# A change to a kernel

A Trainium2 kernel in Tile. Each change is traced through the code before it is run; then its result is given, and at the end why.

## The reference

~~~python
import numpy as np
import jax
import jax.numpy as jnp
def _softmax(x, axis=-1):
    return jax.nn.softmax(x, axis=axis)
def _gelu(x):
    return jax.nn.gelu(x, approximate=True)
def _silu(x):
    return jax.nn.silu(x)
def _sigmoid(x):
    return jax.nn.sigmoid(x)
def _layernorm(x, axis=-1, eps=1e-5):
    m = jnp.mean(x, axis=axis, keepdims=True)
    v = jnp.var(x, axis=axis, keepdims=True)
    return (x - m) / jnp.sqrt(v + eps)
def _scatter_add(tgt, idx, src, axis=0):
    return tgt.at[idx].add(src)
def _segment_sum(src, seg, n):
    return jax.ops.segment_sum(src, seg, n)
kernel_name = 'mk_conv_preact_d2_conv_nchw48_bc757a'
def setup_inputs(seed: int = 0):
    np.random.seed(seed)
    _w = jnp.asarray
    def _rec_inputs():
        import jax
        import jax.numpy as jnp
        _gk = jax.random.key(seed)
        x = -0.0004039 + 1 * jax.random.normal(jax.random.fold_in(_gk, 1), (32, 48, 64, 128), jnp.float32)
        return x
    x = _rec_inputs()
    def _L0_conv_setup():
        import jax, jax.numpy as jnp
        import numpy as np
        B, C, H, W = (32, 48, 64, 128)
        K = 5
        def _conv1d(x, w, b):
            y = jax.lax.conv_general_dilated(x, w, window_strides=(1,), padding=[(2, 2)], dimension_numbers=('NCH', 'OIH', 'NCH'))
            return y + b[None, :, None]
        key = jax.random.key(seed)
        ks = jax.random.split(key, 7)
        s = 0.02
        return {'x': jax.random.normal(ks[0], (B, C, H, W), dtype=jnp.float32), 'down_w': jax.random.normal(ks[1], (C, C, K), dtype=jnp.float32) * s, 'down_b': jax.random.normal(ks[2], (C,), dtype=jnp.float32) * s, 'right_w': jax.random.normal(ks[3], (C, C, K), dtype=jnp.float32) * s, 'right_b': jax.random.normal(ks[4], (C,), dtype=jnp.float32) * s, 'left_w': jax.random.normal(ks[5], (C, C, K), dtype=jnp.float32) * s, 'left_b': jax.random.normal(ks[6], (C,), dtype=jnp.float32) * s}
    _L0_conv_all = _L0_conv_setup()
    _L0_conv_in = {k: v for k, v in _L0_conv_all.items() if k in ('down_w', 'down_b', 'right_w', 'right_b', 'left_w', 'left_b', )}
    del _L0_conv_all
    def _L1_conv_setup():
        import jax, jax.numpy as jnp
        import numpy as np
        B, C, H, W = (32, 48, 64, 128)
        K = 5
        def _conv1d(x, w, b):
            y = jax.lax.conv_general_dilated(x, w, window_strides=(1,), padding=[(2, 2)], dimension_numbers=('NCH', 'OIH', 'NCH'))
            return y + b[None, :, None]
        key = jax.random.key(seed)
        ks = jax.random.split(key, 7)
        s = 0.02
        return {'x': jax.random.normal(ks[0], (B, C, H, W), dtype=jnp.float32), 'down_w': jax.random.normal(ks[1], (C, C, K), dtype=jnp.float32) * s, 'down_b': jax.random.normal(ks[2], (C,), dtype=jnp.float32) * s, 'right_w': jax.random.normal(ks[3], (C, C, K), dtype=jnp.float32) * s, 'right_b': jax.random.normal(ks[4], (C,), dtype=jnp.float32) * s, 'left_w': jax.random.normal(ks[5], (C, C, K), dtype=jnp.float32) * s, 'left_b': jax.random.normal(ks[6], (C,), dtype=jnp.float32) * s}
    _L1_conv_all = _L1_conv_setup()
    _L1_conv_in = {k: v for k, v in _L1_conv_all.items() if k in ('down_w', 'down_b', 'right_w', 'right_b', 'left_w', 'left_b', )}
    del _L1_conv_all
    return {
        "x": x,
        "L0_conv_down_w": _L0_conv_in["down_w"],
        "L0_conv_down_b": _L0_conv_in["down_b"],
        "L0_conv_right_w": _L0_conv_in["right_w"],
        "L0_conv_right_b": _L0_conv_in["right_b"],
        "L0_conv_left_w": _L0_conv_in["left_w"],
        "L0_conv_left_b": _L0_conv_in["left_b"],
        "L1_conv_down_w": _L1_conv_in["down_w"],
        "L1_conv_down_b": _L1_conv_in["down_b"],
        "L1_conv_right_w": _L1_conv_in["right_w"],
        "L1_conv_right_b": _L1_conv_in["right_b"],
        "L1_conv_left_w": _L1_conv_in["left_w"],
        "L1_conv_left_b": _L1_conv_in["left_b"],
    }
def reference(x, L0_conv_down_w, L0_conv_down_b, L0_conv_right_w, L0_conv_right_b, L0_conv_left_w, L0_conv_left_b, L1_conv_down_w, L1_conv_down_b, L1_conv_right_w, L1_conv_right_b, L1_conv_left_w, L1_conv_left_b):
    import jax
    import jax.numpy as jnp
    def _L0_conv_ref(x, down_w, down_b, right_w, right_b, left_w, left_b):
        import jax, jax.numpy as jnp
        import numpy as np
        B, C, H, W = (32, 48, 64, 128)
        K = 5
        def _conv1d(x, w, b):
            y = jax.lax.conv_general_dilated(x, w, window_strides=(1,), padding=[(2, 2)], dimension_numbers=('NCH', 'OIH', 'NCH'))
            return y + b[None, :, None]
        Bb, Cc, Hh, Ww = x.shape
        def step(w, b):
            def f(carry, inp):
                nxt = inp + _conv1d(carry, w, b)
                return (nxt, nxt)
            return f
        xs = jnp.moveaxis(x, 2, 0)
        d0 = xs[0]
        _, d_rest = jax.lax.scan(step(down_w, down_b), d0, xs[1:])
        D = jnp.concatenate([d0[None], d_rest], 0)
        seq = jnp.concatenate([D[Hh - 3::-1], D[Hh - 1:Hh]], 0)
        u0 = D[Hh - 1]
        _, u_rest = jax.lax.scan(step(down_w, down_b), u0, seq)
        U = jnp.concatenate([u0[None], u_rest], 0)[::-1]
        ws = jnp.moveaxis(jnp.moveaxis(U, 0, 2), 3, 0)
        r0 = ws[0]
        _, r_rest = jax.lax.scan(step(right_w, right_b), r0, ws[1:])
        R = jnp.concatenate([r0[None], r_rest], 0)
        l0 = R[Ww - 1]
        _, l_rest = jax.lax.scan(step(left_w, left_b), l0, R[Ww - 2::-1])
        L = jnp.concatenate([l0[None], l_rest], 0)[::-1]
        return jnp.moveaxis(L, 0, 3)
    def _L1_conv_ref(x, down_w, down_b, right_w, right_b, left_w, left_b):
        import jax, jax.numpy as jnp
        import numpy as np
        B, C, H, W = (32, 48, 64, 128)
        K = 5
        def _conv1d(x, w, b):
            y = jax.lax.conv_general_dilated(x, w, window_strides=(1,), padding=[(2, 2)], dimension_numbers=('NCH', 'OIH', 'NCH'))
            return y + b[None, :, None]
        Bb, Cc, Hh, Ww = x.shape
        def step(w, b):
            def f(carry, inp):
                nxt = inp + _conv1d(carry, w, b)
                return (nxt, nxt)
            return f
        xs = jnp.moveaxis(x, 2, 0)
        d0 = xs[0]
        _, d_rest = jax.lax.scan(step(down_w, down_b), d0, xs[1:])
        D = jnp.concatenate([d0[None], d_rest], 0)
        seq = jnp.concatenate([D[Hh - 3::-1], D[Hh - 1:Hh]], 0)
        u0 = D[Hh - 1]
        _, u_rest = jax.lax.scan(step(down_w, down_b), u0, seq)
        U = jnp.concatenate([u0[None], u_rest], 0)[::-1]
        ws = jnp.moveaxis(jnp.moveaxis(U, 0, 2), 3, 0)
        r0 = ws[0]
        _, r_rest = jax.lax.scan(step(right_w, right_b), r0, ws[1:])
        R = jnp.concatenate([r0[None], r_rest], 0)
        l0 = R[Ww - 1]
        _, l_rest = jax.lax.scan(step(left_w, left_b), l0, R[Ww - 2::-1])
        L = jnp.concatenate([l0[None], l_rest], 0)[::-1]
        return jnp.moveaxis(L, 0, 3)
    def _gn(v, G=16, eps=1e-5):
        B_, C_, H_, W_ = v.shape
        g = v.reshape(B_, G, C_ // G, H_, W_)
        m = jnp.mean(g, axis=(2, 3, 4), keepdims=True)
        s = jnp.var(g, axis=(2, 3, 4), keepdims=True)
        return ((g - m) / jnp.sqrt(s + eps)).reshape(v.shape)
    def _ln_c(v, eps=1e-6):
        m = jnp.mean(v, axis=1, keepdims=True)
        s = jnp.var(v, axis=1, keepdims=True)
        return (v - m) / jnp.sqrt(s + eps)
    def _ln_t(v, eps=1e-5):
        m = jnp.mean(v, axis=-1, keepdims=True)
        s = jnp.var(v, axis=-1, keepdims=True)
        return (v - m) / jnp.sqrt(s + eps)
    def _to_tokens(v):
        B_, C_, H_, W_ = v.shape
        return v.reshape(B_, C_, H_ * W_).transpose(0, 2, 1)
    def _from_tokens(t, like):
        B_, C_, H_, W_ = like.shape
        return t.transpose(0, 2, 1).reshape(B_, C_, H_, W_)
    x = x + _L0_conv_ref(_gn(x), L0_conv_down_w, L0_conv_down_b, L0_conv_right_w, L0_conv_right_b, L0_conv_left_w, L0_conv_left_b)
    x = x + _L1_conv_ref(_gn(x), L1_conv_down_w, L1_conv_down_b, L1_conv_right_w, L1_conv_right_b, L1_conv_left_w, L1_conv_left_b)
    return x
~~~

## The kernel

This version passes the check below. Parts that the changes do not touch are left out, as marked.

~~~python
from contextlib import ExitStack
import concourse.bass as bass
import concourse.tile as tile
from concourse import mybir
from concourse._compat import with_exitstack
F32 = mybir.dt.float32
AF = mybir.ActivationFunctionType
ALU = mybir.AluOpType
C = 48
ODD = 64
P = ODD + C
TAPS = 5
GROUPS = 16
GN_EPS = 1e-5
SIDES = (slice(0, C), slice(ODD, ODD + C))
GB = 8
E8 = 8
FULL = 128
NG = E8 * C // FULL
NQ = 4
LOAD = 16
DOWN, RIGHT, LEFT = range(3)
PIECES = (
    (0, 0, 48, 0, 0),
    (1, 0, 48, 0, 48),
    (2, 0, 32, 0, 96),
    (2, 32, 48, 1, 0),
    (3, 0, 48, 1, 16),
# ... lines 29 to 49 left out
    for e, c0, c1, i, p0 in PIECES:
# ... lines 51 to 56 left out
        at, to, n = mine[0]
# ... lines 58 to 66 left out
PHASES = (
# ... lines 68 to 80 left out
JOINED = (8, 9)
# ... lines 82 to 91 left out
):
    nc = tc.nc
    B, _, H, W = x.shape
    NK = W // E8
    NH = H // E8
    KQ = NK // NQ
    WQ = W // NQ
    N = NK * GB
    RUN = KQ * GB
    LINE = E8 * RUN
    UNIT = NH * LINE
    SLOT = 2 * NG * UNIT
    HALF = H // 2
    NGRP = B // GB
    BN = 512
    CHANNEL = H * W * GB
    PAD = 1024
    WEIGHTS = NG * NG * FULL
    PR = C * H // FULL
    NBN = PR * W // BN
# ... lines 112 to 114 left out
    stat_pool = ctx.enter_context(tc.tile_pool(name="stat", bufs=1))
    dram = ctx.enter_context(tc.tile_pool(name="dram", bufs=1, space=bass.MemoryType.DRAM))
    ps_step = ctx.enter_context(
        tc.tile_pool(name="ps_step", bufs=1, space=bass.MemoryType.PSUM)
    )
    ps_rows = ctx.enter_context(
        tc.tile_pool(name="ps_rows", bufs=1, space=bass.MemoryType.PSUM)
    )
    ps_stat = ctx.enter_context(
        tc.tile_pool(name="ps_stat", bufs=1, space=bass.MemoryType.PSUM)
    )
    def const(shape, name):
        return cpool.tile(shape, F32, tag=name, name=name)
    arena = const([FULL, 3 * SLOT + 4 * UNIT], "arena")
    slot = [arena[:, i * SLOT : (i + 1) * SLOT] for i in range(3)]
    stage = arena[:, 3 * SLOT :].rearrange("p (i n) -> p i n", i=4)
    early = const([FULL, 3 * WEIGHTS + NG * N + BN], "early")
# ... lines 132 to 138 left out
    mask_x = const([FULL, FULL], "mask_x")
    maskp = const([FULL, NG, FULL], "maskp")
# ... lines 141 to 145 left out
    junk = early[:, 3 * WEIGHTS + NG * N :]
# ... lines 147 to 151 left out
    source = [
        [
            dram.tile([E8 * NQ, C, UNIT], F32, tag=f"xin{g}", name=f"xin{g}")
            if g
            else dram.tile([C, H, NQ, LINE], F32, tag=f"xin{g}", name=f"xin{g}")
            for g in range(NGRP)
# ... lines 158 to 168 left out
    spill = [
        dram.tile([2 * NG, FULL, UNIT], F32, tag=f"spill{i}", name=f"spill{i}")
# ... lines 171 to 173 left out
    held = {
        (j, half): dram.tile([NG, FULL, UNIT], F32, tag=f"held{j}{half}", name=f"held{j}{half}")
        for j in HELD
        for half in range(2)
    }
    def by_row(t, e, h0, h1):
        t = t.rearrange("c (i q a e n) -> e a c i q n", i=E8, q=NQ, a=NH, e=E8)[e, h0 // E8]
        t = t[:, h0 % E8 : h0 % E8 + h1 - h0]
        return t.rearrange("c i q n -> c (i q) n")
    def whole_row(t, e, h0, h1):
        t = t.rearrange("c (i a e n) -> e a c i n", i=E8, a=NH, e=E8)[e, h0 // E8]
        return t[:, h0 % E8 : h0 % E8 + h1 - h0]
    def x_by_row(t, e, h0, h1):
        t = t.rearrange("(i q) c (a e n) -> e a c i q n", i=E8, a=NH, e=E8)[e, h0 // E8]
# ... lines 188 to 198 stand in the diff
        t = t[q].rearrange("a (i c) (e n) -> e c (a i) n", i=E8, e=E8)
        return t[e, :, h0:h1]
    def by_unit(t, o, j):
        at = [(o * FULL, 0, FULL)]
        if o == NG - 1:
            at = [(6 * C, 0, 2 * C), (5 * C + C // 3, 2 * C, FULL)]
        t = t[j].rearrange("a m n -> m a n")
        return [(t[r : r + p1 - p0], p0, p1) for r, p0, p1 in at]
    def by_line(t):
        return t.rearrange("p (a n) -> p a n", a=NH)
    def x_put(t, r):
        t = t.rearrange("(i q) c (a n) -> i (c a) q n", i=E8, a=NH)[r % E8]
        return t.rearrange("(p r) q n -> r p q n", r=PR // E8)[r // E8]
    def by_col(t, e, j):
        return t.rearrange("c (i q n) -> i q c n", i=E8, q=NQ)[e, j]
    def part_of_rows(t, e, j):
        return t.rearrange("c (i m q n) -> i q c m n", i=E8, q=NQ, n=RUN)[e, j]
    def dma(dst, src, queue=None):
        (queue or nc.sync).dma_start(dst, src)
# ... lines 218 to 235 left out
    coeffs = {}
# ... lines 237 to 244 left out
        for c0, c1, i, p0, at, to, n in WEIGHT_RUNS:
# ... lines 246 to 264 left out
        for e, c0, c1, o, p0 in PIECES:
# ... lines 266 to 268 left out
    def make_masks():
        blocks(mask_x.rearrange("p (g n) -> p g n", g=GROUPS), E8)
        each = mask_in[:, 0]
        blocks(each.rearrange("p (g n) -> p g n", g=GROUPS), C // GROUPS)
        for e, c0, c1, o, p0 in PIECES:
            nc.gpsimd.tensor_copy(maskp[:, o, p0 : p0 + c1 - c0], each[:, c0:c1])
# ... lines 275 to 283 left out
    def stat_tile(shape, name, key):
        return stat_pool.tile(shape, F32, tag=name, name=f"{name}_{key}")
# ... lines 286 to 289 left out
        key = f"r{pair}"
        mv = stat_tile([FULL, NG, 2, GB, 2], "mv_r", key)
        for s, one in enumerate(stats):
            yield from one(mv[:, :, s], slack)
        mv = mv.rearrange("p o s b t -> p o (s b) t")
        mean_p, var_p = mv[:, :, :, 0], mv[:, :, :, 1]
        ps = ps_stat.tile([FULL, 2 * NG + 2, n], F32, tag="ps_stat", name=f"ps_{key}")
        mean, var = ps[:, 2 : 2 + NG], ps[:, 2 + NG :]
# ... lines 298 to 304 left out
        dev, mean_s, var_s, std = (
            half.rearrange("p (g b) -> p g b", g=NG)
            for t in (stats[1].sum, stats[1].dev2)
            for half in t.rearrange("p (t i) q -> t p (i q)", t=2)
        )
# ... lines 310 to 321 left out
        for _ in range(slack):
# ... lines 323 to 333 left out
        for _ in range(slack):
            yield
        scale, offset = (
            stat_pool.tile([FULL, NG, n], F32, tag=f"{t}{key}", name=f"{t}{key}")
            for t in ("scale", "offset")
        )
# ... lines 340 to 350 left out
    def scaling(key, layer, g, averages, slack=0):
        yield from averages(key, slack)
        mean_p, var_p = averages.result
# ... lines 354 to 356 left out
        ps = ps_stat.tile([FULL, 2 + 2 * NG, GB], F32, tag="ps_stat", name=f"ps_{key}")
        both = ps[:, 2:].rearrange("p (o t) b -> p o t b", t=2)
        var, mean = both[:, :, 0], both[:, :, 1]
# ... lines 360 to 366 left out
        scale, offset = (
            stat_pool.tile(
                [FULL, NG, GB], F32, tag=f"{t}{layer}{g % 2}", name=f"{t}{layer}{g}"
            )
            for t in ("scale", "offset")
        )
        coeffs[layer, g] = scale, offset
        dev = spare[:, 0:1]
# ... lines 375 to 401 left out
        for _ in range(slack):
# ... lines 403 to 405 left out
        var_s = small("var")
        nc.vector.tensor_scalar(var_s, var, GN_EPS, None, ALU.add)
        nc.vector.tensor_copy(mean_s, mean)
        std = small("std")
        nc.scalar.activation(std, var_s, AF.Sqrt)
        yield
        yield
        for _ in range(slack):
            yield
        r0 = std
        nc.vector.reciprocal(r0, std)
        t0 = spare
        pool.tensor_tensor(t0, var_s, r0, ALU.mult)
        pool.tensor_tensor(t0, t0, r0, ALU.mult)
        yield
        pool.tensor_scalar(t0, t0, -0.5, 1.5, ALU.mult, ALU.add)
# ... lines 422 to 427 stand in the diff
            self.mv = stat_tile([FULL, 1, GB, 2], "mv_x", key)
            if nv:
                self.st = stat_tile([FULL, nv, NBN * 6], "bn", key)
            if nv < GB:
                self.sum, self.neg, self.dev2 = (
                    stat_tile([FULL, GB, NBN], f"{n}_x", key)[:, nv:] for n in ("sum", "neg", "dev2")
                )
        def take(self, i, nat, b):
            for n in range(nat.shape[-1] // BN):
                at = slice(6 * (i + n), 6 * (i + n + 1))
                nc.vector.bn_stats(self.st[:, b, at], nat[:, b, n * BN : (n + 1) * BN])
        def aggregate(self, b):
            nc.vector.bn_aggr(self.mv[:, 0, b], self.st[:, b])
        def take_others(self, i, nat):
            k = nat.shape[-1] // BN
            for square in (False, True):
                for b in range(self.nv, GB):
                    for n in range(k):
                        at = b - self.nv, slice(i + n, i + n + 1)
                        piece = nat[:, b, n * BN : (n + 1) * BN]
                        if square:
                            nc.scalar.activation(
# ... lines 450 to 452 left out
                                bias=self.neg[:, at[0], at[1]],
                                accum_out=self.dev2[:, at[0], at[1]],
                            )
                        else:
                            nc.scalar.activation(
# ... lines 458 to 460 left out
                                accum_out=self.sum[:, at[0], at[1]],
# ... lines 462 to 465 left out
        def __call__(self, key, slack):
            mv = self.mv
            pool = nc.gpsimd if slack else nc.vector
            yield
            if self.nv < GB:
                n = GB - self.nv
                mean = stat_tile([FULL, GB], "mean_x", key)[:, 0:n]
                nc.vector.tensor_reduce(mean, self.sum, mybir.AxisListType.X, ALU.add)
                nc.vector.tensor_scalar(mean, mean, 1.0 / (NBN * BN), None, ALU.mult)
                nc.vector.tensor_copy(mv[:, 0, self.nv :, 0], mean)
                yield
                dev = self.neg
                pool.tensor_tensor(
                    dev, dev, mean.unsqueeze(2).to_broadcast([FULL, n, NBN]), ALU.add
                )
                pool.tensor_tensor(dev, dev, dev, ALU.mult)
                yield
                pool.tensor_scalar(self.dev2, self.dev2, 1.0 / BN, None, ALU.mult)
                pool.tensor_tensor(dev, dev, self.dev2, ALU.add)
                for _ in range(slack):
                    yield
                var = stat_tile([FULL, GB], "var_x", key)[:, 0:n]
                nc.vector.tensor_reduce(var, dev, mybir.AxisListType.X, ALU.add)
# ... lines 489 to 494 stand in the diff
        def take(self, j, g, nat, b):
            view = nat.rearrange("p (n b) -> p b n", b=GB)
            nc.vector.bn_stats(self.st[:, g * GB + b, 6 * j : 6 * (j + 1)], view[:, b])
        def __call__(self, mv, slack):
            for g in range(NG):
                for b in range(GB):
                    nc.vector.bn_aggr(mv[:, g, b], self.st[:, g * GB + b])
                yield
    class ResultStatsA:
        def __init__(self, key):
            self.key = key
            self.sum, self.neg, self.dev2 = (
                stat_tile([FULL, NG * GB, NQ], n, key) for n in ("sum", "neg", "dev2")
            )
        def take(self, j, g, nat):
            n = UNIT // GB
            view = nat.rearrange("p (n b) -> p b n", b=GB)
            at = slice(g * GB, (g + 1) * GB)
            for b in range(GB):
                i = g * GB + b
                nc.scalar.activation(
                    junk[:, 0:n], view[:, b], AF.Identity, accum_out=self.sum[:, i, j : j + 1]
                )
            nc.scalar.mul(self.neg[:, at, j], self.sum[:, at, j], -1.0 / n)
            for b in range(GB):
                i = g * GB + b
                nc.scalar.activation(
                    junk[:, 0:n],
                    view[:, b],
                    AF.Square,
                    bias=self.neg[:, i, j : j + 1],
                    accum_out=self.dev2[:, i, j : j + 1],
                )
        def __call__(self, mv, slack):
# ... lines 529 to 537 left out
            dev = self.neg
# ... lines 539 to 547 left out
            flat = sums[:, 1].rearrange("p g b -> p (g b)")
# ... lines 549 to 551 left out
    def flat(b):
        return x[b].rearrange("c h w -> (c h w)").rearrange("(p m) -> p m", p=FULL)
    def take_in(g, r0, nat):
        n = nat.shape[-1] // W
        src = x[g * GB : (g + 1) * GB].rearrange("b c h w -> b (c h w)")
        src = src.rearrange("b (p m) -> p b m", p=FULL)
        dma(nat, src[:, :, r0 * W : (r0 + n) * W])
    def permute(nat, r0, perm, engines):
        rows = perm.shape[-1] // (W * GB)
        src = nat.rearrange("p b (r q k e) -> p r q e k b", q=NQ, k=KQ, e=E8)
        dst = perm.rearrange("p (r q e k b) -> p r q e k b", r=rows, q=NQ, e=E8, b=GB)
        for i in range(rows * NQ):
            r, q = divmod(i, NQ)
            eng = engines[i * len(engines) // (rows * NQ)]
            copy = eng.copy if eng is nc.scalar else eng.tensor_copy
            copy(dst[:, r, q], src[:, r0 + r, q])
    def put_out(g, r, perm):
# ... lines 569 to 578 stand in the diff
        first = k
        while first in JOINED:
            first -= 1
        since = k - first
        turned = (since + 1) // 2 % 2 if h < HALF else since % 2
        c = h % HALF // E8
        return HALF // E8 - 1 - c if turned else c
    def rows_at(k, h0, h1):
        places = sorted(place(k, h) for h in range(h0, h1, E8))
        at = places[0] * E8 + h0 % E8
        assert h0 // HALF == (h1 - 1) // HALF and places[-1] - places[0] == len(places) - 1
        return row_views(k)[h0 // HALF][:, :, at : at + h1 - h0]
    def row(k, h):
        return rows_at(k, h, h + 1)[:, :, 0]
    def move_rows(k, h0, h1, to_dram):
        _, layer, g = PHASES[k]
        t = (ups if to_dram else source)[layer][g]
        for h in range(h0, h1, E8):
            end = min(h1, h + E8)
            view = rows_at(k, h, end)
            for o in range(NG):
                for e, c0, c1, p0 in pieces(o):
                    here = view[p0 : p0 + c1 - c0, o]
                    if to_dram and (layer, g) in WHOLE:
                        dma(whole_row(t, e, h, end)[c0:c1], here)
                        continue
                    here = here.rearrange("p h (q n) -> p (h q) n", q=NQ)
# ... lines 606 to 612 stand in the diff
        if turned:
            for h in range(h0, h1, E8):
                take_rows(k, h, h + E8, o)
            return
        view = rows_at(k, h0, h1)
        for e, c0, c1, p0 in pieces(o):
            here = view[p0 : p0 + c1 - c0, o]
            for q in range(NQ):
                dma(
                    here[:, :, q * RUN : (q + 1) * RUN],
                    by_quarter(source[layer][g], e, h0, h1, q)[c0:c1],
                )
    def scale_rows(k, h0, h1, groups=range(NG)):
        _, layer, g = PHASES[k]
        scale, offset = coeffs[layer, g]
        view = rows_at(k, h0, h1).rearrange("p o h (k b) -> p o b (h k)", b=GB)
        for o in groups:
            for b in range(GB):
                args = view[:, o, b], scale[:, o, b : b + 1], offset[:, o, b : b + 1]
                nc.scalar.activation(
                    args[0], args[0], AF.Identity, bias=args[2], scale=args[1]
                )
    def scale_at_once(k, h0, h1, eng, o0=0, o1=NG):
        _, layer, g = PHASES[k]
        view = rows_at(k, h0, h1)[:, o0:o1]
        view = view.rearrange("p o h (k b) -> p o (h k) b", b=GB)
        for t, op in zip(coeffs[layer, g], (ALU.mult, ALU.add)):
            t = t[:, o0:o1].unsqueeze(2).to_broadcast([FULL, o1 - o0, (h1 - h0) * NK, GB])
            eng.tensor_tensor(view, view, t, op)
# ... lines 642 to 644 left out
    def load_unit(k, j, i):
        _, layer, pair = PHASES[k]
# ... lines 647 to 649 left out
        for e, c0, c1, p0 in pieces(o):
# ... lines 651 to 656 left out
        _, layer, pair = PHASES[k]
        o, half = UNITS[i]
        here, there = quarter(k, 0)[:, half, o], spill[2 * layer + pair][i]
# ... lines 660 to 664 left out
        _, layer, pair = PHASES[k]
# ... lines 666 to 677 left out
    def add_residual(k, j, i, nat, eng=nc.gpsimd):
# ... lines 679 to 682 left out
        _, layer, pair = PHASES[k]
        o, half = UNITS[i]
        for there, p0, p1 in by_unit(source[1][2 * pair + half], o, j):
# ... lines 686 to 692 left out
        src = by_image(quarter(k, j)[:, half, o])
# ... lines 694 to 703 left out
        for n, (e, c0, c1, p0) in enumerate(pieces(o)):
# ... lines 705 to 712 left out
        src = held[j, half].rearrange("o p (a b n) -> (o p a) b n", a=NH, b=GB)
        for n, c0, c1, g, p0 in PIECES:
# ... lines 715 to 717 left out
    def step(key, weights, b_at, src, inp, dst, whole, part, turn=lambda t: t):
        ps = [
            ps_step.tile([FULL, 2 * N], F32, tag=f"step{o}", name=f"step{o}_{key}")
            for o in range(NG)
        ]
# ... lines 723 to 746 left out
        _, layer, g = PHASES[k]
# ... lines 748 to 766 left out
        _, layer, g = PHASES[ku]
# ... lines 768 to 790 left out
        _, layer, pair = PHASES[k]
# ... lines 792 to 830 left out
    def at(t, fn, *args):
        agenda.append((t, len(agenda), fn, args))
# ... lines 833 to 838 left out
    def plan_input(g, times, work, lag, nats, perms):
        stats = InputStats(f"x{g}", 0)
        rows = nats[0].shape[-1] // W
        ahead, pieces_of = len(nats), rows * W // BN
        per = rows * W * GB // perms[0].shape[-1]
        for j, t in enumerate(times):
            nat = nats[j % ahead]
            if g > 1:
                at(t - 5.5, take_in, g, rows * j, nat)
            for i in range(per):
                perm, r = perms[i % len(perms)], i * rows // per
                at(t + i * work / per, permute, nat, r, perm, [nc.gpsimd])
                at(t + i * work / per + 4, put_out, g, rows * j + r, perm)
            at(t + lag, stats.take_others, pieces_of * j, nat)
            if g == 1 and j + ahead < len(times):
                at(t + 7, take_in, g, rows * (j + ahead), nat)
        t += work + lag + (0, 2, 4, 4)[g]
        spread(t, scaling(f"x{g}", 0, g, stats, 0), 1)
    def plan_rows(k, t0, prev):
        layer = PHASES[k][1]
# ... lines 859 to 865 stand in the diff
            ahead, scaled = (-54, -43, 0, 11), (-22, -8, 16, 30)
            if not PHASES[k][1]:
                ahead, scaled = (-36, -26, 0, 11), (-18, -8, 16, 30)
        if k in JOINED:
            for i in range(H // E8):
                h, t = i * E8, t0 + 2 * i * E8
                for o in range(NG):
                    at(t - 34 + 2 * o, take_rows, k, h, h + E8, o)
                at(t - 17, scale_rows, k, h, h + E8)
        elif k:
            for i in range(4):
                if PHASES[k][1]:
                    for o in range(NG):
                        t = t0 + ahead[i] - 2 + 3 * o
                        at(t, take_rows, k, i * LOAD, (i + 1) * LOAD, o)
                else:
                    at(t0 + ahead[i], move_rows, k, i * LOAD, (i + 1) * LOAD, False)
                at(t0 + scaled[i], scale_rows, k, i * LOAD, (i + 1) * LOAD)
        following = PHASES[k + 1][0] == "cols"
        for i in range(H // E8):
            h0 = H - E8 * (i + 1)
# ... lines 887 to 900 left out
    def plan_cols(k, t0, prev):
        _, layer, pair = PHASES[k]
        n = 2 * NG
        after = prev == "cols"
# ... lines 905 to 913 left out
        end = left + W - 1
# ... lines 915 to 923 left out
        stats = None
        if layer == 0:
            stats = ResultStatsV(f"r{2 * pair}"), ResultStatsA(f"r{2 * pair + 1}")
        tiles = [stage[:, i] for i in range(4)]
# ... lines 928 to 966 left out
        if final:
            at(end + 4, last_results, k)
# ... lines 969 to 971 left out
    def last_results(k):
        for i, nat in enumerate(last_tiles(k)):
            perm = (*(stage[:, n] for n in range(4)), *spare_tiles)[i]
            add_residual(k, 0, i, nat, nc.vector)
            permute_unit(k, 0, i, perm, (nc.scalar, nc.gpsimd, nc.vector))
            store_result(k, 0, i, perm)
    starts, end = [], 0
    for k, (kind, *_) in enumerate(PHASES):
        n = (H if kind == "rows" else W) - 1
        starts.append(end - 2 * n if k in JOINED else end)
        end = starts[-1] + (2 if k in JOINED else 1) * n + (2 if k + 1 in JOINED else 1) * n
    for k, (kind, layer, _) in enumerate(PHASES):
        (plan_rows if kind == "rows" else plan_cols)(k, starts[k], PHASES[k - 1][0])
# ... lines 985 to 992 stand in the diff
    times = [starts[2] + 7 + 15 * j for j in range(6)]
    plan_input(3, times, 6, 1, nats, tiles[2:4])
    def more_weights(key, layer, way):
        load_weights(key, layer, way)
    at(starts[1] + 20, load_row_masks)
    at(starts[1] + 40, spread_row_masks)
    at(starts[3] + 50, more_weights, "right", 0, RIGHT)
    at(starts[3] + 54, more_weights, "left", 0, LEFT)
    at(starts[5] + 70, more_weights, "down1", 1, DOWN)
    at(starts[6] + 50, more_weights, "right", 1, RIGHT)
    at(starts[6] + 54, more_weights, "left", 1, LEFT)
    def first_group():
        def aside(dst, src):
            dma(dst, src, nc.scalar)
# ... lines 1007 to 1029 stand in the diff
            for j in range(TAPS):
                d, si = divmod(TAPS - 1 - j, 2)
                to = kernel[0:C, j * C : (j + 1) * C]
                dma(to, w[SIDES[si], 0, DOWN, d, SIDES[0]], nc.scalar if j % 2 else nc.sync)
            dma(kernel[0:C, TAPS * C :], bias[0:C].rearrange("c l k -> c (l k)"), nc.scalar)
        def make_ident():
            nc.vector.memset(shift[:, 0 : 2 * (span + FULL)], 0.0)
            for s, (p0, p1) in enumerate(SETS):
                at = s * (span + FULL)
                whole, part = shift[:, at : at + span], shift[:, at + span : at + span + FULL]
                for t, base in ((whole, start), (part, 2 * C - C // 3)):
                    nc.gpsimd.affine_select(
                        t,
                        t,
                        pattern=[[1, t.shape[-1]]],
# ... lines 1045 to 1052 left out
            for s, (p0, p1) in enumerate(SETS):
                at = s * (span + FULL)
                nc.gpsimd.affine_select(
# ... lines 1056 to 1060 left out
                    base=p1 - 1,
                    channel_multiplier=-1,
                )
        def place_kernel(i):
            ps = ps_rows.tile([FULL, BN], F32, tag=f"rows{i}", name=f"rows{i}")
            todo = [(selects(PIECES[0]), zeros, slice(0, NG * FULL + 6))]
            for piece in PIECES:
                e, c0, c1, o, p0 = piece
                if o == i:
                    m = selects(piece)
                    for run in WEIGHT_RUNS:
                        if run[0:4] == (c0, c1, i, p0):
                            _, _, _, _, at, to, n = run
                            todo.append((m, kernel[:, at : at + n], slice(to, to + n)))
                    tail = slice(NG * FULL, NG * FULL + 6)
                    todo.append((m, kernel[:, TAPS * C :], tail))
            for j, (lhs, rhs, to) in enumerate(todo):
# ... lines 1078 to 1110 stand in the diff
            nc.scalar.copy(
                row_views(0)[0][:, o, s * four : (s + 1) * four],
# ... lines 1113 to 1176 stand in the diff
        while agenda and agenda[0][0] <= t:
            _, _, fn, args = agenda.pop(0)
            in_order(fn, *args)
    for k in range(len(PHASES)):
        for units, one in scans(k):
            catch_up(done)
            in_order(one)
            done += units
    catch_up(float("inf"))
_WAYS = ("down", "right", "left")
def _weights(np, inputs):
    w = np.zeros((P, 2, 3, 3, P), np.float32)
    b = np.zeros((P, 2, 3), np.float32)
    for layer in range(2):
        for way, name in enumerate(_WAYS):
            taps = np.asarray(inputs[f"L{layer}_conv_{name}_w"]).transpose(2, 1, 0)
            bias = np.asarray(inputs[f"L{layer}_conv_{name}_b"])
# ... lines 1194 to 1207 left out
def kernel(**inputs):
# ... lines 1209 to 1216 left out
        nc.dram_tensor(name, a.shape, mybir.dt.from_np(a.dtype), kind="ExternalInput").ap()
        for name, a in arrays.items()
    ]
    args.append(nc.dram_tensor("out_0", x.shape, F32, kind="ExternalOutput").ap())
# ... lines 1221 to 1224 left out
~~~

## The check

Each version is built for the chip and then run in the instruction-level simulator with its race detector on. The run must end, and the outputs must be finite and agree with the reference within bounds. A version can fail by a data race, a semaphore race, a deadlock, NaN or inf, wrong values, a read of memory that it has not written, or a refusal by the build. The simulator fills memory that was never written with NaN and refuses most reads of bytes that still belong to an earlier tile. Tile gives a tile its slot at its first write; tiles of one tag take their slots in the order in which the code first writes them, while other ready work may be reordered; a deadlock over slots is found when the kernel is built.

## Change 1, to the kernel above

~~~diff
--- before.py
+++ after.py
@@ -188,11 +188,6 @@
         return t[:, h0 % E8 : h0 % E8 + h1 - h0].rearrange("c i q n -> c (i q) n")
     def x_by_col(t, e, j):
         return t[e * NQ + j]
-    def natural_row(t, e, h0, h1):
-        return t.rearrange("c h q (e n) -> e c (h q) n", e=E8)[e, :, h0 * NQ : h1 * NQ]
-    def natural_put(t, r):
-        t = t.rearrange("c (a i) q n -> i (c a) (q n)", i=E8)[r % E8]
-        return t.rearrange("(p r) n -> r p n", r=PR // E8)[r // E8]
     def natural_col(t, e, j):
         return t.rearrange("c (a i) q n -> i q c a n", i=E8)[e, j]
     def by_quarter(t, e, h0, h1, q):
@@ -422,6 +417,38 @@
         pool.tensor_tensor(scale, r0, t0, ALU.mult)
         pool.tensor_tensor(offset, mean_s, scale, ALU.mult)
         pool.tensor_scalar(offset, offset, -1.0, None, ALU.mult)
+    def first_scaling(stats, masks, masks_out):
+        key = "x0"
+        mean_p, var_p = stats.mv[:, :, 0], stats.mv[:, :, 1]
+        ps = ps_stat.tile([FULL, 2 + 2 * NG, GB], F32, tag="ps_stat", name=f"ps_{key}")
+        var, mean = ps[:, 2 : 2 + NG], ps[:, 2 + NG :]
+        dev, r0 = (stat_tile([FULL, NG, GB], n, key) for n in ("dev", "std"))
+        dev = dev[0:P, 0]
+        def over_sets(to, weights, rhs):
+            nc.tensor.matmul(to, weights[0:P], rhs, start=True, stop=True)
+        over_sets(ps[0:P, 0], masks, mean_p)
+        for o in range(NG):
+            over_sets(mean[:, o], masks_out[:, o], mean_p)
+        scale, offset = (
+            stat_pool.tile([FULL, NG, GB], F32, tag=f"{t}00", name=f"{t}00")
+            for t in ("scale", "offset")
+        )
+        coeffs[0, 0] = scale, offset
+        far = ps[0:P, 1]
+        nc.vector.tensor_tensor(far, mean_p, ps[0:P, 0], ALU.subtract)
+        nc.vector.tensor_tensor(dev, mean_p, ps[0:P, 0], ALU.subtract)
+        nc.vector.tensor_tensor(far, far, dev, ALU.mult)
+        nc.vector.tensor_tensor(dev, far, var_p, ALU.add)
+        for o in range(NG):
+            over_sets(var[:, o], masks_out[:, o], dev)
+        nc.vector.tensor_scalar(var, var, GN_EPS, None, ALU.add)
+        nc.scalar.activation(r0, var, AF.Sqrt)
+        nc.vector.reciprocal(r0, r0)
+        nc.vector.tensor_tensor(var, var, r0, ALU.mult)
+        nc.vector.tensor_tensor(var, var, r0, ALU.mult)
+        nc.vector.tensor_scalar(var, var, -0.5, 1.5, ALU.mult, ALU.add)
+        nc.vector.tensor_tensor(scale, var, r0, ALU.mult)
+        nc.vector.scalar_tensor_tensor(offset, mean, -1.0, scale, ALU.mult, ALU.mult)
     class InputStats:
         def __init__(self, key, nv):
             self.nv = nv
@@ -489,6 +516,46 @@
                 nc.vector.tensor_scalar(mv[:, 0, self.nv :, 1], var, 1.0 / NBN, None, ALU.mult)
                 yield
             self.result = mv[:, :, :, 0], mv[:, :, :, 1]
+    class FirstStats:
+        def __init__(self, n):
+            key = "x0"
+            self.mv = stat_tile([FULL, 1, GB, 2], "mv_x", key)[0:P, 0]
+            self.nv = 6
+            self.st = stat_tile([FULL, self.nv, n * 6], "bn", key)[0:P]
+            part, neg = (stat_tile([FULL, GB, NBN], f"{t}_x", key) for t in ("sum", "neg"))
+            part, neg = (t.rearrange("p b n -> p (b n)")[0:P] for t in (part, neg))
+            m = (GB - self.nv) * n
+            self.part = part[:, 0 : 3 * m].rearrange("p (b i t) -> p b i t", i=n, t=3)
+            self.neg = neg[:, 0:m].rearrange("p (b i) -> p b i", i=n)
+            nc.vector.memset(self.part[:, :, :, 0], float(BN))
+        def take(self, i, nat):
+            for b in range(self.nv):
+                nc.vector.bn_stats(self.st[:, b, 6 * i : 6 * (i + 1)], nat[0:P, b])
+        def take_others(self, i, nat):
+            others = range(GB - self.nv)
+            for b in others:
+                nc.scalar.activation(
+                    junk[0:P],
+                    nat[0:P, self.nv + b],
+                    AF.Identity,
+                    scale=1.0 / BN,
+                    accum_out=self.part[:, b, i, 1:2],
+                )
+            nc.scalar.mul(self.neg[:, :, i], self.part[:, :, i, 1], -1.0)
+            for b in others:
+                nc.scalar.activation(
+                    junk[0:P],
+                    nat[0:P, self.nv + b],
+                    AF.Square,
+                    bias=self.neg[:, b, i : i + 1],
+                    accum_out=self.part[:, b, i, 2:3],
+                )
+        def aggregate(self):
+            for b in range(GB):
+                st = self.st[:, b] if b < self.nv else self.part[:, b - self.nv]
+                if b >= self.nv:
+                    st = st.rearrange("p i t -> p (i t)")
+                nc.vector.bn_aggr(self.mv[:, b], st)
     class ResultStatsV:
         def __init__(self, key):
             self.st = stat_tile([FULL, NG * GB, NQ * 6], "bn", key)
@@ -569,10 +636,7 @@
         n = perm.shape[-1] // (W * GB)
         for i in range(n):
             one = perm[:, i * W * GB : (i + 1) * W * GB]
-            if g:
-                dma(x_put(source[0][g], r + i), one.rearrange("p (q n) -> p q n", q=NQ))
-            else:
-                dma(natural_put(source[0][g], r + i), one)
+            dma(x_put(source[0][g], r + i), one.rearrange("p (q n) -> p q n", q=NQ))
     def row_views(k):
         return [slot[i].rearrange("p (o h n) -> p o h n", o=NG, h=HALF) for i in slots(k)]
     def place(k, h):
@@ -606,7 +670,7 @@
                     if to_dram:
                         dma(by_row(t, e, h, end)[c0:c1], here)
                     else:
-                        dma(here, (x_by_row if g else natural_row)(t, e, h, end)[c0:c1])
+                        dma(here, x_by_row(t, e, h, end)[c0:c1])
     def take_rows(k, h0, h1, o):
         _, layer, g = PHASES[k]
         turned = h1 - h0 > E8 and place(k, h0) > place(k, h0 + E8)
@@ -859,7 +923,7 @@
         down, up = (2 if k in JOINED else 1), (2 if k + 1 in JOINED else 1)
         t_up = t0 + down * (H - 1)
         if k == 1:
-            ahead, scaled = (-34, -18, -3, 12), (-12, -2, 17, 33)
+            ahead, scaled = (-32, -18, -3, 12), (-12, -2, 17, 33)
         elif prev == "cols":
             ahead, scaled = (-28, -12, 4, 20), (-13, 3, 19, 35)
         else:
@@ -985,8 +1049,8 @@
     def wide_nat(i0, n):
         return arena[:, i0 : i0 + GB * n * W].rearrange("p (b m) -> p b m", b=GB)
     tiles = [stage[:, i] for i in range(4)]
-    nats1 = [wide_nat(2 * SLOT + i * UNIT * 2, 4) for i in range(4)]
-    plan_input(1, [starts[0] + 44 + 7.5 * j for j in range(6)], 5, 1, nats1, tiles[2:4])
+    nats1 = [wide_nat(2 * SLOT + i * UNIT * 2, 4) for i in (1, 2, 0, 3)]
+    plan_input(1, [starts[0] + 48 + 7.5 * j for j in range(6)], 5, 1, nats1, tiles[2:4])
     nats = [wide_nat(3 * SLOT, 4)]
     times = [starts[1] + 7 + 15 * j for j in range(6)]
     plan_input(2, times, 6, 1, nats, tiles[2:4])
@@ -1007,23 +1071,29 @@
         shift = wt["left"].rearrange("p i n -> p (i n)")
         start = 7 * C // 3
         span = 2 * FULL + start - C // 3 - ODD
-        SETS = ((0, C), (ODD, ODD + C))
+        SETS = tuple((side.start, side.stop) for side in SIDES)
         def selects(piece, s=0):
             e, c0, c1, o, p0 = piece
             at = s * (span + FULL)
             at += span if c0 and p0 else start - p0 + c0
             return shift[:, at : at + FULL]
-        rows = PR // 2
         four = E8 // 2
         n = W * GB
-        parts = [wide_nat(SLOT + i * SLOT, rows) for i in range(2)]
-        top = wide_nat(3 * SLOT, four)
-        turned = stage[:, 2:4].rearrange("p i n -> p (i n)").rearrange("p (r n) -> p r n", n=n)
-        stats = InputStats("x0", GB)
+        chunks = H // E8
+        slot1, slot2, wide = SLOT, 2 * SLOT, four * n
+        nats = [wide_nat(slot2 + i * wide, four) for i in range(3)]
+        nats += [wide_nat(slot1 + i * wide, four) for i in range(3)]
+        nats += [nats[2], nats[1]]
+        def whole(at):
+            return arena[:, at : at + wide].rearrange("p (r n) -> p r n", n=n)
+        ways = [whole(at) for at in (3 * SLOT, 3 * SLOT + wide, slot2)]
+        turned = [ways[i] for i in (0, 1, 2, 0, 1, 2, 1, 0)]
+        stats = FirstStats(chunks)
         free = WEIGHTS + 2 * n
         zeros = early[:, free : free + NG * FULL + 6]
         free += NG * FULL + 6
         kernel = early[:, free : free + TAPS * C + 6]
+        masks, masks_out = mask_x[:, 0:P], maskp
         def load_kernel():
             nc.vector.memset(kernel, 0.0)
             nc.vector.memset(zeros, 0.0)
@@ -1078,33 +1148,15 @@
                 nc.tensor.matmul(ps[:, to], lhs, rhs, start=j == 0, stop=j == len(todo) - 1)
             nc.scalar.copy(wt["down0"][:, i], ps[:, 0 : NG * FULL])
             nc.scalar.copy(bd[:, i].rearrange("p l k -> p (l k)"), ps[:, NG * FULL :][:, 0:6])
-        free = [
-            row_views(0)[0][:, o, h : h + 8].rearrange("p h n -> p (h n)")
-            for h in (8, 16, 24)
-            for o in range(NG)
-        ]
-        free += [early[:, WEIGHTS + i * n : WEIGHTS + (i + 1) * n] for i in range(2)]
-        free += [turned[:, r] for r in range(four)]
-        order = [*range(0, 4), *range(8, 12), *range(4, 8), *range(16, 20)]
-        order += [*range(12, 16), *range(20, 24)]
-        free += [top.rearrange("p b m -> p (b m)")[:, r * n : (r + 1) * n] for r in range(four)]
-        tiles = free + free[3:]
-        put = [0]
-        def put_rows(*engines):
-            for eng in engines:
-                r, perm = order[put[0]], tiles[put[0]]
-                put[0] += 1
-                permute(parts[r // rows], r % rows, perm, (eng,))
-                put_out(0, r, perm)
         def rows_by_product(s, o):
             ps = ps_rows.tile([FULL, four * N], F32, tag=f"rows{o}", name=f"rows{o}_{s}")
-            src = turned.rearrange("p r (q e n) -> p e r q n", q=NQ, e=E8)
+            src = turned[0].rearrange("p r (q e n) -> p e r q n", q=NQ, e=E8)
             mine = [piece for piece in PIECES if piece[3] == o]
             for i, piece in enumerate(mine):
                 nc.tensor.matmul(
                     ps.rearrange("p (r q n) -> p r q n", r=four, q=NQ),
-                    selects(piece, s),
-                    src[:, piece[0]],
+                    selects(piece, s)[0:P],
+                    src[0:P, piece[0]],
                     start=i == 0,
                     stop=i == len(mine) - 1,
                 )
@@ -1113,64 +1165,113 @@
                 ps.rearrange("p (r n) -> p r n", n=N),
             )
         pool, act = nc.gpsimd, nc.scalar
-        def scale_shared(h0, h1):
-            scale_rows(0, h0, h1, range(1))
-            for o in range(1, NG):
-                scale_at_once(0, h0, h1, pool, o, o + 1)
+        src = x[0:GB].rearrange("b c h w -> c b (h w)")
+        def load(i):
+            for s, (p0, p1) in enumerate(SETS):
+                at = (i * E8 + s * four) * W
+                queue = act if i == 0 and s else nc.sync
+                here = src[:, :, at : at + four * W]
+                dma(nats[i][p0:p1], here, queue)
+                if i in (0, 5) and not s:
+                    dma(nats[i][C:ODD], here[0 : ODD - C], queue)
+        def turn(i, *engines):
+            for r in range(four):
+                engine = engines[r % len(engines)]
+                permute(nats[i][0:P], r, turned[i][0:P, r], (engine,))
+        def move(i):
+            parts = turned[i].rearrange("p r (q e n) -> p e r q n", q=NQ, e=E8)
+            for s, (p0, p1) in enumerate(SETS):
+                h = i * E8 + s * four
+                view = rows_at(0, h, h + four)
+                for e, c0, c1, o, q0 in PIECES:
+                    here = view[q0 : q0 + c1 - c0, o]
+                    dma(
+                        here.rearrange("p h (q n) -> p h q n", q=NQ),
+                        parts[p0 + c0 : p0 + c1, e],
+                    )
+        def put(i):
+            for s, (p0, p1) in enumerate(SETS):
+                h = i * E8 + s * four
+                to = source[0][0][:, h : h + four]
+                dma(to.rearrange("c h q n -> c h (q n)"), turned[i][p0:p1])
+        between = slice(ODD // 2, ODD)
+        load(0)
+        for i in (1, 2):
+            nc.vector.memset(nats[i][between], 0.0)
         load_kernel()
-        src = x[0:GB].rearrange("b c h w -> c b (h w)")
-        queues = (nc.sync, nc.scalar)
-        here = [src[:, :, s * four * W : (s + 1) * four * W] for s in range(2)]
-        for s, (p0, p1) in enumerate(SETS):
-            dma(top[p0:p1], here[s], queues[s])
-        for s, (p0, p1) in enumerate(SETS):
-            dma(top[p1 : p0 + ODD], here[s][0 : ODD - C], queues[s])
-        for i in range(2):
-            for b in range(GB):
-                dma(parts[i][:, b], flat(b)[:, i * rows * W : (i + 1) * rows * W])
+        dma(masks[0:P], mask, nc.scalar)
+        load(1)
+        load(2)
         nc.vector.memset(junk[:, BN - 1 :], 0.0)
         nc.scalar.activation(junk[:, BN - 1 :], junk[:, BN - 1 :], AF.Sqrt)
         make_ident()
-        for r in range(four):
-            permute(top, r, turned[:, r], ((pool, act)[r % 2],))
-        for o in range(NG):
-            rows_by_product(0, o)
-        make_masks()
-        for b in range(GB):
-            stats.take(0, parts[0], b)
-        for o in range(NG):
-            put_rows(pool, act)
-            rows_by_product(1, o)
-        for o in range(NG):
-            put_rows(pool, act)
-            place_kernel(o)
-        for b in range(GB):
-            stats.take(NBN // 2, parts[1], b)
-            stats.aggregate(b)
-        put_rows(act, pool, act)
-        for _ in scaling("x0", 0, 0, stats):
-            pass
+        pool.memset(nats[3][between], 0.0)
+        there = nats[4][between].rearrange("p b n -> p (b n)")
+        act.copy(there, zeros[between, 0:1].to_broadcast(there.shape))
+        for i in range(3, 6):
+            load(i)
+        place_kernel(0)
+        turn(0, pool, act)
+        place_kernel(1)
+        place_kernel(2)
+        stats.take(0, nats[0])
+        stats.take_others(0, nats[0])
+        turn(1, pool)
+        stats.take(1, nats[1])
+        stats.take_others(1, nats[1])
+        rows_by_product(0, 0)
+        turn(2, pool, act)
+        stats.take(2, nats[2])
+        stats.take_others(2, nats[2])
+        load(6)
+        load(7)
+        rows_by_product(0, 1)
+        for i in range(3, 6):
+            stats.take(i, nats[i])
+            stats.take_others(i, nats[i])
+            for j in ((2, 3), (4,), (5,))[i - 3]:
+                rows_by_product(*divmod(j, NG))
+        for e, c0, c1, o, q0 in PIECES:
+            pool.tensor_copy(masks_out[0:P, o, q0 : q0 + c1 - c0], masks[0:P, c0:c1])
+        for i in range(6, chunks):
+            stats.take(i, nats[i])
+            stats.take_others(i, nats[i])
+        move(1)
+        put(0)
+        stats.aggregate()
+        first_scaling(stats, masks, masks_out)
         scale_at_once(0, 0, 2, nc.vector)
         scale_at_once(0, 2, 4, nc.vector)
-        put_rows(pool, act, pool)
-        move_rows(0, 8, 12, False)
-        put_rows(pool, act, pool, act, pool, act)
-        scale_shared(8, 12)
-        for h in (12, 16, 20, 24, 32, 40, 48, 56):
-            end = h + (four if h < 24 else E8)
-            move_rows(0, h, end, False)
-            if h < 40:
-                scale_shared(h, end)
+        scale_rows(0, 8, 16)
+        put(1)
+        move(2)
+        put(2)
+        turn(3, pool)
+        turn(4, pool)
+        move(3)
+        put(3)
+        turn(5, pool)
+        turn(7, pool)
+        move(4)
+        put(4)
+        turn(6, pool)
+        for i in (5, 6):
+            move(i)
+            put(i)
         take_in(1, 0, nats1[0])
+        move(7)
+        take_in(1, four, nats1[1])
+        put(7)
     in_order(first_group)
-    for h in (4, 6):
-        for o in range(NG):
-            at(starts[0] + h - 3, scale_at_once, 0, h, h + 2, nc.vector, o, o + 1)
-    at(starts[0] + 10, scale_rows, 0, 40, 48)
-    for j in range(1, 4):
-        at(starts[0] + 22 + j, take_in, 1, 4 * j, nats1[j])
-    at(starts[0] + 26, scale_at_once, 0, 48, 56, nc.gpsimd)
-    at(starts[0] + 33, scale_at_once, 0, 56, 64, nc.gpsimd)
+    for i in range(2 * NG):
+        j, o = divmod(i, NG)
+        h = E8 // 2 + 2 * j
+        at(starts[0] + i, scale_at_once, 0, h, h + 2, nc.vector, o, o + 1)
+    at(starts[0] + 12, make_masks)
+    for i in range(2, H // E8):
+        at(starts[0] + E8 * i - 11, scale_rows, 0, E8 * i, E8 * (i + 1))
+    for j in (2, 3):
+        at(starts[0] + 25 + 4 * j, take_in, 1, 4 * j, nats1[j])
     agenda.sort(key=lambda a: a[:2])
     done = 0
     def catch_up(t):
~~~

### Trace

1. Inventory, in diff order.
   - `natural_row` and `natural_put` are removed.
   - `first_scaling` is added (tags `ps_stat`, `dev`, `std`, `scale00`, `offset00`).
   - `FirstStats` is added (tags `mv_x`, `bn`, `sum_x`, `neg_x`).
   - `put_out` and `move_rows` lose their g = 0 branch.
   - `plan_rows` for k = 1 starts at -32 instead of -34.
   - `nats1` is reordered (1, 2, 0, 3), and group 1 times move from 44 to 48.
   - `first_group` gets eight chunks on 112 partitions, aliases `nats` and `turned`, and gains `load/turn/move/put`. `mask` is loaded into `mask_x`.
   - The agenda gets new scaling times, and `make_masks` goes to 12.

2. Sizes. N = 128, UNIT = 2048, SLOT = 12288, n = 1024, `wide` = 4096. `nats` 0..2 sit at 24576, 28672 and 32768; 3..5 at 12288, 16384 and 20480; 6 is 2's place and 7 is 1's. `ways` are 36864, 40960 and 24576, and the last ends at 28672. The arena ends at 45056, exactly where way 1 ends. All are in bounds.

3. Can a chunk be overwritten before its readers? `turned[2]` lies on `nats[0]`; `turn(2, pool, act)` follows `turn(0)`, `take(0)` and `take_others(0)`. `load(6)` follows `turn(2)` and its statistics. `load(7)` follows `turn(1)` and the statistics of chunk 1. All are views of one Tile tile, so WAR edges follow this text order.

4. `turned` reuse. Chunk 3 takes way 0 after `rows_by_product` 0..5 and `put(0)`. Chunk 4 takes way 1 after `move(1)` and `put(1)`, and 5 takes way 2 after `move(2)` and `put(2)`. Chunk 7 takes way 0 after `move(3)` and `put(3)`, and 6 takes way 1 after `move(4)` and `put(4)`. No result is lost, and every chunk 0..7 has one `put`.

5. Do `move(4)`..`move(7)` destroy inputs? Which slots `slots(0)` names is in lines left out. If the upper half is slot 1, `move(4)` touches 12288 + 4096·o + 0..1023, which is inside `nats` 3, 4 and 5. `turn(3)`, `turn(4)` and `turn(5)` stand before it, as do their statistics. Chunks 6 and 7 lie in slot 2. This holds.

6. The gap, partitions 48..63. A NaN times a zero weight would spoil a product. Chunks 0 and 5 fill `nats[i][C:ODD]` by DMA with 16 channels. Chunks 1 and 2 get a vector memset of 32..63 before their loads, 3 a Pool memset, and 4 an ACT copy of `zeros`, which `load_kernel` wrote earlier. Chunks 6 and 7 inherit zeros, since their loads write only 0..47 and 64..111. All rows 0..111 are finite, and products now contract over `[0:P]` only.

7. Products. `src[0:P, e]` has 4·4·32 = 512 columns, one bank. The calls are (0,0), (0,1), then 2→(0,2), 3→(1,0), 4→(1,1), 5→(1,2): six, all there. Tags `rows0..2` are first written by `place_kernel`, then by the products, in the same order. `make_ident` precedes both.

8. Statistics. Each partition sees 8 chunks × 512 = 4096 elements, half a channel plane, and the two sides make 8192. `st` is 6·48 = 288 floats, the same as the old 8·36. `part` takes 3·16 = 48 of GB·NBN = 48, and `neg` 16. `part` triples are 512, the mean (`scale=1/BN`), and the summed squares about it (`bias=neg`). This is count, mean and count·variance, eight triples; the Trainium skill does not give the layout of a `bn_stats` record. Would an exact variance be wanted in place 2? Count-weighted M2 is what an aggregate of such triples needs; the printed lines do not contradict it.

9. Slot order. `InputStats("x1")` and its fellows call `stat_tile` while planning, before `FirstStats`. The slot goes at first write, and the memset in `FirstStats` comes first. Group 1 writes from time 49. No cycle results.

10. `first_scaling`. `ps` is 64 floats in one bank. Every matmul has `start=True, stop=True`, so clearing written-bits costs nothing: the data stays and nothing accumulates. `far` takes SBUF and PSUM inputs, one PSUM input each time, and all operands start at partition 0. The group variance is the average of (mean_p − mean)² + var_p. Then come Sqrt, reciprocal, one Newton step 1.5 − 0.5·v·r², scale, and offset = −mean·scale. GpSimd touches no PSUM here. The algebra is right.

11. Masks. `masks_out[0:P, o, q0:...]` is written for all of PIECES, 8·48 = 384 columns, before use, and weights are read at `[0:P]` only. `mask` needs shape [112,112] with 1/6 weights across both sides and zero gap rows. Its declaration and content are in lines left out; it remains the open point.

12. `make_masks` at 12 overwrites both masks after `first_scaling` has read them, and before group 1's averaging near 93. Where `mask_in` lives is left out.

13. Moves. `parts[p0+c0:p0+c1, e]` is [n,4,4,32], and `here` is the same shape. Partitions come from dim 0 on both sides. `put` writes [48,4,1024] into `[C,H,NQ,LINE]` with (q e k b) inside, the order the old row tile had, so `natural_col` still reads the right bytes. `natural_row` and `natural_put` have no printed user left: `plan_input` is for g = 1..3, and `plan_rows` skips loading at k = 0.

14. Is scaling in time? Rows 0..3 and 8..15 are scaled in the group. Rows 4–5 are scaled at 0, 1, 2 and rows 6–7 at 3, 4, 5. `catch_up(done)` runs before step `done`, which makes row done + 1: row 4 is needed at 3, and row 6 at 5, whose last item has time 5 and is popped first. Chunk 2 at 5 is needed at 15, and chunk 7 at 45 is needed at 55. No row is scaled twice: 4..7, then 16..63. The margin on row 6 is zero but closed by `<= t`.

15. Group 1. `nats1[0]` is at 28672, after `turn(7)`; `nats1[1]` at 32768, after `turn(6)`; 24576 at time 33 and 36864 at 37, after their puts. The perms `stage[2:4]` are 40960 and up, disjoint from `nats1[3]`. The last `put_out` is 85.5 + 2.5 + 4 = 92, and `move_rows` for k = 1 is at 126 − 32 = 94. At the old -34 it would have tied; -32 clears it. Scaling starts at 93.5 and `scale_rows` comes at 114, leaving 21 turns for the generator. Its full yield count is partly left out; the printed yields are well below 20.

16. Space. New growth is at most the `dev` tag, 96 bytes. The total cannot be formed.

17. Weighing. No fault is found in the printed lines. The riskiest new access is `turned[2]` on top of `nats[0]`, closed by `turn(2, pool, act)` standing after `stats.take_others(0, nats[0])`. Remaining doubt lies in the content of `mask` and the aggregate of hand-made triples; a fault there would give wrong values. The forecast is a pass.

Verdict before the run: it passes the check (chance of passing: 80 in 100).

### Result

The version passed the check. It also gave the right result on a Trainium2 chip.

## Why change 1 passed

A near version produced NaN or inf:

~~~text
NonfiniteError: xin1_81 has 4096 nan elements, 8.333333333333332%
~~~

From that version to this one:

~~~diff
--- before.py
+++ after.py
@@ -924,5 +924,5 @@
         t_up = t0 + down * (H - 1)
         if k == 1:
-            ahead, scaled = (-34, -18, -3, 12), (-12, -2, 17, 33)
+            ahead, scaled = (-32, -18, -3, 12), (-12, -2, 17, 33)
         elif prev == "cols":
             ahead, scaled = (-28, -12, 4, 20), (-13, 3, 19, 35)
~~~

The most fragile place is the handover of group 1's permuted input through DRAM. In straight code such as this kernel's, Tile by itself orders a read behind a write only when the write stands earlier in the text. The agenda sets that text order, by the key `a[:2]`: time, then order of planning.

The change moved the inputs to `starts[0] + 48 + 7.5 * j`. The last piece has t = 85.5, and its second `put_out` falls at 85.5 + 2.5 + 4 = 92. It writes rows 22 and 23. With `starts[1]` = 126, `-34` also puts `move_rows` at 92. `plan_rows` ran before `plan_input`, so the read wins the tie and reaches `xin1` before the last rows are written.

The message fits exactly. One such DMA reads 48 channels times 1024 elements, 49152, of which 4096 is 8.33 percent. Rows 22 and 23 are two of eight values of `r % E8`, in one of three values of `r // E8`: 2/8 times 1/3 is 1/12, or 16 channels times 2 rows times 128.

`ahead` = `(-32, -18, -3, 12)` moves the read to 94, behind the put at 92. In the earlier kernel, with base 44, the last put fell at 88, ahead of 92. The rule comes from the code's sort and the NaN fill of unwritten memory; the message confirms it.

The trace in hindsight. Step 15 decided it: "At the old -34 it would have tied; -32 clears it". The figures recount to 92 against 92, and 94 in this version. It left unsaid that `plan_rows` is planned first, so the tie goes to the read.

The result settles the doubts of steps 8 and 11: the hand-made triples of 512, mean and squared sum aggregate correctly, and `mask` has suitable content. It also settles the yield count in step 15. Step 5 on `slots(0)`, step 12 on `mask_in` and the space total in step 16 rested on left-out lines.

To carry over. When a change delays producers in a time-sorted agenda, recompute the last write's time against the first read's, and resolve a tie by the order in which the two were planned.
